# A change to a kernel

A Trainium2 kernel in raw Bass. Each change is traced through the code before it is run; then its result is given, and at the end why.

## The inputs

The reference program's inputs, by name, type and shape:

~~~text
x: float32 [8, 256, 256]
ctx_768: float32 [8, 77, 192]
L0_attn_wq: float32 [256, 1024]
L0_attn_wk_down: float32 [256, 64]
L0_attn_wv_down: float32 [256, 64]
L0_attn_wk_up: float32 [32, 128]
L0_attn_wv_up: float32 [32, 128]
L0_attn_wo: float32 [1024, 256]
L0_xattn_Wq: float32 [256, 256]
L0_xattn_bq: float32 [256]
L0_xattn_Wk: float32 [192, 256]
L0_xattn_bk: float32 [256]
L0_xattn_Wv: float32 [192, 256]
L0_xattn_bv: float32 [256]
L0_xattn_W1: float32 [256, 512]
L0_xattn_b1: float32 [512]
L0_xattn_W2: float32 [512, 256]
L0_xattn_b2: float32 [256]
L0_ffn_w1: float32 [1024, 256]
L0_ffn_b1: float32 [1024]
L0_ffn_w2: float32 [256, 1024]
L0_ffn_b2: float32 [256]
~~~

## The kernel

This version passes the check below. Parts that the changes do not touch are left out, as marked.

~~~python
from contextlib import ExitStack
import numpy as np
import concourse.bass as bass
from concourse import mybir
F32 = mybir.dt.float32
BF16 = mybir.dt.bfloat16
F16 = mybir.dt.float16
ALU = mybir.AluOpType
ACT = mybir.ActivationFunctionType
AX = mybir.AxisListType.X
P = 128
LN_EPS = 1e-5
RMS_EPS = 1e-6
AMAX_EPS = 1e-5
QMAX = 127.0
ROUND32 = 1.5 * 2.0 ** 23
ROUND16 = 1.5 * 2.0 ** 10
MASKED = -1e30
GROUPS = ("sp", "sa", "so", "xp", "xs", "xo", "xm", "f1", "f2", "pro")
ORDER = dict(
    pe="""
        pro.k3.0 pro.v3.0 pro.wq0.0 sp.xT.0 pro.wq1.0 pro.wqk0.0 sp.k.0 pro.wqk1.0 pro.v6.0 sp.q.0 pro.v2.0 sp.v.0
# ... lines 23 to 88 left out
    dve="""
# ... lines 90 to 104 left out
        xm.resid1.1 xs.sb11.2 f2.hq1.0 so.den1.3 so.inv1.3 so.rd1.3 so.y1.3 xs.sb10.2 f1.stat1.1 f1.aggr1.1 f1.cen1.1
        f1.amax1.1 so.den0.3 so.inv0.3 so.rd0.3 so.y0.3 sa.mxA.4 f2.hq0.0 sa.sbA0.4 sa.sbA1.4 sp.stat0.6 sp.stat1.6
        sp.aggr0.6 sp.aggr1.6 so.resid.3 f1.q1.1 f2.out1.0 xp.stat0.3 xp.stat1.3 xp.aggr0.3 xp.aggr1.3 f1.q0.1
        sa.mxB.4 xo.T0.2 xo.inv0.2 xo.u0.2 xo.y0.2 f1.h2.1 f1.h3.1 sa.sbB1.4 xo.T1.2 xo.inv1.2 xo.u1.2 xo.y1.2
        f2.out0.0 sa.sbB0.4 f1.h1.1 f1.h0.1 f2.hmax1.1 xs.mx0.3 f2.hmax0.1 xs.sb01.3 xs.sb00.3 xm.resid1.2 xs.mx1.3
        xs.sb11.3 xm.resid0.2 f1.stat1.2 f1.aggr1.2 f1.cen1.2 f1.amax1.2 xs.sb10.3 f1.stat0.2 f1.aggr0.2 f1.cen0.2
        f1.amax0.2 sp.stat0.7 sp.stat1.7 sp.aggr0.7 sp.aggr1.7 sa.mxA.5 f1.q1.2 f2.hq0.1 so.den1.4 so.inv1.4 so.rd1.4
        so.y1.4 so.den0.4 so.inv0.4 so.rd0.4 so.y0.4 sa.sbA1.5 xo.T0.3 f1.q0.2 sa.sbA0.5 so.resid.4 xp.stat0.4
        xp.stat1.4 xp.aggr0.4 xp.aggr1.4 f2.out0.1 f2.hq1.1 f1.h2.2 xo.inv0.3 xo.u0.3 xo.y0.3 f1.h3.2 xo.T1.3 f1.h0.2
        xo.inv1.3 xo.u1.3 xo.y1.3 sa.mxB.5 f1.h1.2 sa.sbB1.5 sa.sbB0.5 f2.hmax1.2 xs.mx0.4 f2.hmax0.2 f2.out1.1
        xm.resid1.3 xs.sb00.4 xs.sb01.4 xm.resid0.3 f1.stat1.3 f1.aggr1.3 f1.cen1.3 f1.amax1.3 f2.hq0.2 xs.mx1.4
        f1.stat0.3 f1.aggr0.3 f1.cen0.3 f1.amax0.3 xs.sb11.4 xs.sb10.4 so.den0.5 so.inv0.5 so.rd0.5 so.y0.5 sa.mxA.6
        so.den1.5 so.inv1.5 so.rd1.5 so.y1.5 f1.q1.3 xo.T0.4 sa.sbA0.6 f1.q0.3 sa.sbA1.6 so.resid.5 f2.hq1.2
# ... lines 118 to 120 left out
        f1.cen1.4 f1.amax1.4 xs.sb11.5 so.den0.6 so.inv0.6 so.rd0.6 so.y0.6 xs.sb10.5 so.den1.6 so.inv1.6 so.rd1.6
        so.y1.6 f2.hq0.3 f2.out1.2 f1.q1.4 sa.mxA.7 so.resid.6 sa.sbA1.7 f1.q0.4 sa.sbA0.7 xp.stat0.6 xp.stat1.6
        xp.aggr0.6 xp.aggr1.6 f2.out0.2 f2.hq1.3 sa.mxB.7 sa.sbB0.7 xo.T0.5 f1.h0.4 f1.h3.4 f1.h1.4 xo.inv0.5 xo.u0.5
        xo.y0.5 xo.T1.5 f1.h2.4 sa.sbB1.7 f2.hmax0.4 xo.inv1.5 xo.u1.5 xo.y1.5 xs.mx0.6 xm.resid0.5 xs.sb00.6
        f2.hmax1.4 xs.sb01.6 f1.stat0.5 f1.aggr0.5 f1.cen0.5 f1.amax0.5 so.den1.7 so.inv1.7 so.rd1.7 so.y1.7
        f2.out0.3 xs.mx1.6 f1.q0.5 xs.sb11.6 so.den0.7 so.inv0.7 so.rd0.7 so.y0.7 xm.resid1.5 f2.out1.3 xs.sb10.6
        f1.stat1.5 f1.aggr1.5 f1.cen1.5 f1.amax1.5 so.resid.7 f2.hq1.4 xp.stat0.7 xp.stat1.7 xp.aggr0.7 xp.aggr1.7
        f1.q1.5 f2.hq0.4 xo.T0.6 xo.T1.6 f1.h0.5 f1.h1.5 f1.h2.5 xo.inv0.6 xo.u0.6 xo.y0.6 xo.inv1.6 xo.u1.6 xo.y1.6
        f1.h3.5 f2.out0.4 f2.hmax0.5 xs.mx0.7 xs.sb01.7 xs.sb00.7 f2.hq0.5 xm.resid0.6 f1.stat0.6 f1.aggr0.6
        f1.cen0.6 f1.amax0.6 xs.mx1.7 xs.sb10.7 xs.sb11.7 f1.q0.6 xm.resid1.6 xo.T0.7 xo.inv0.7 xo.u0.7 xo.y0.7
        f1.stat1.6 f1.aggr1.6 f1.cen1.6 f1.amax1.6 f1.h0.6 f2.hmax1.5 f1.h1.6 xo.T1.7 f1.q1.6 xo.inv1.7 xo.u1.7
        xo.y1.7 xm.resid0.7 f1.stat0.7 f1.aggr0.7 f1.cen0.7 f1.amax0.7 f2.hq1.5 f1.h3.6 f1.h2.6 f2.hmax0.6 f1.q0.7
        xm.resid1.7 f1.stat1.7 f1.aggr1.7 f1.cen1.7 f1.amax1.7 f2.hq0.6 f2.out1.4 f1.h1.7 f1.h0.7 f2.hmax1.6 f1.q1.7
        f2.out0.5 f2.hmax0.7 f2.hq1.6 f1.h2.7 f1.h3.7 f2.out1.5 f2.hmax1.7 f2.hq0.7 f2.hq1.7 f2.out1.6 f2.out0.6
        f2.out0.7 f2.out1.7
    """,
# ... lines 137 to 168 left out
EMPTIED = {
# ... lines 170 to 227 left out
QUAD_EMPTIED = {
# ... lines 229 to 234 left out
    def __init__(self, sems, of):
        self.sem = sems
        self.count = {}
        for eng, order in ORDER.items():
            mine = [s for s in order.split() if s.split(".")[0] == of]
            for n, s in enumerate(mine):
                _, step, i = s.split(".")
                self.count[eng, step, int(i)] = n + 1
    def after(self, eng, step, i):
        return self.sem[eng], self.count[eng, step, i] if i >= 0 else 0
    def last(self, eng, steps, i):
        return max((self.after(eng, step, i) for step in steps), key=lambda a: a[1])
class Ring:
    def __init__(self, banks, fills):
        self.banks, self.fills = banks, fills
        self.place = {f[:3]: n for n, f in enumerate(fills)}
    def bank(self, of, what, i):
        return self.banks[self.place[of, what, i] % len(self.banks)]
    def emptied(self, of, what, i):
        n = self.place[of, what, i] - len(self.banks)
        return self.fills[n][3] if n >= 0 else None
def head_at(c, r):
    return 4 * (r % 2) + 2 * c + r // 2
def decoder_kernel(nc, x, ctxT, wqT, wkupT, wvupT, wo, wkv, xq, xbq, xk, xv, xw1, xb1, xw2, xb2,
                   fw1T, fb1, fw2T, fb2, ident_c, ident16_c, mask_c, part_c, out):
    B, T, D = x.shape
    M = ctxT.shape[1] // B
    KC = D // P
    TT = T // P
    HS, HX = 8, 16
    L = 32
    DX = D // HX
    FH = fw1T.shape[1]
    FC = FH // P
    MC = xw1.shape[1] // P
    CK = ctxT.shape[0] - P
    Q4 = 4
    Q2 = 2
    NB = T // 32
    SCALE_SA = float(wqT.shape[0] // HS) ** -0.5
    SCALE_XA = float(DX) ** -0.5
# ... lines 276 to 278 left out
    with ExitStack() as ctx:
        def sb(name, shape, dt=F32):
            return ctx.enter_context(nc.sbuf_tensor(name, shape, dt))
        def sem(name):
            return ctx.enter_context(nc.semaphore(name))
# ... lines 284 to 296 left out
        fb2_s = sb("fb2_s", [P, TT, D])
        t1 = sb("t1", [P, KC, FH], BF16)
        t2 = sb("t2", [P, FC, D], BF16)
        kbd = sb("kbd", [P, KC, B, Q2, M])
        vone = sb("vone", [P, B, HX, L])
        ident = sb("ident", [P, P])
        identb = sb("identb", [P, P], BF16)
        identh = sb("identh", [P, P], F16)
        mask2 = sb("mask2", [P, 2 * P], BF16)
        part = sb("part", [P, Q2])
        ones = sb("ones", [P, L])
        onesq = sb("onesq", [P, P])
        mhalf = sb("mhalf", [P, 4])
        junk = sb("junk", [P, 2])
        wsum = sb("wsum", [P, 2])
        wmean = sb("wmean", [P, 2])
        winv = sb("winv", [P, 2])
        a_st = sb("a_st", [P, TT, 6])
        a_mv = sb("a_mv", [P, TT, 2])
        a_ve = sb("a_ve", [P, TT])
        a_rs = sb("a_rs", [P, TT])
        a_xn = sb("a_xn", [P, TT, D])
        a_xT = sb("a_xT", [P, KC, T])
        a_q = [sb(f"a_q{n}", [P, KC, T]) for n in range(2)]
        a_k = [sb(f"a_k{n}", [P, T]) for n in range(2)]
        a_k2 = [sb(f"a_k2{n}", [P, T]) for n in range(2)]
        a_v = [sb(f"a_v{n}", [P, TT, 2 * L]) for n in range(2)]
        a_nmA = sb("a_nmA", [P, 4, KC])
        a_nmB = sb("a_nmB", [P, 4, KC])
        a_sA = sb("a_sA", [P, 4, KC, P])
        a_sB = sb("a_sB", [P, 4, KC, T])
        a_p = sb("a_p", [P, KC, 4, 3, P])
        a_t = sb("a_t", [P, KC, NB, 32])
        a_r = sb("a_r", [P, KC, NB])
        a_rd = sb("a_rd", [P, KC, NB, 32])
        a_y = sb("a_y", [P, KC, T])
        c_st = sb("c_st", [P, TT, 6])
        c_mv = sb("c_mv", [P, TT, 2])
        c_ve = sb("c_ve", [P, TT])
        c_rs = sb("c_rs", [P, TT])
        c_xn = sb("c_xn", [P, TT, D])
        c_xT = sb("c_xT", [P, KC, T])
        c_q = [sb(f"c_q{n}", [P, KC, T]) for n in range(2)]
        c_nm = sb("c_nm", [P, TT, 4, KC * Q2])
        c_s = sb("c_s", [P, TT, 4, KC * Q2, M])
        c_p = sb("c_p", [P, HX, T])
        c_t = sb("c_t", [P, TT, NB, 2, 32])
        c_r = sb("c_r", [P, TT, NB, 2])
        c_u = sb("c_u", [P, TT, NB, 32])
        c_y = sb("c_y", [P, TT, KC, P])
        c_h = sb("c_h", [P, MC, T])
        f_st = sb("f_st", [P, TT, 6])
        f_mv = sb("f_mv", [P, TT, 2])
        f_s = sb("f_s", [P, 16, TT])
        f_hs = sb("f_hs", [P, TT])
        f_c = sb("f_c", [P, TT, D])
        f_q = sb("f_q", [P, TT, D], F16)
        f_qT = sb("f_qT", [P, KC, T], BF16)
        f_h = sb("f_h", [P, TT, FH])
        f_sq = sb("f_sq", [P, TT, FH], BF16)
        f_hq = sb("f_hq", [P, TT, FH], F16)
        f_hT = sb("f_hT", [P, TT, FC, P], BF16)
        f_o = sb("f_o", [P, TT, D])
        wqT_s = c_p[:, 0:HS, :]
        wq_t = a_y
        wo_s = c_p[:, HS:2 * HS, :]
        fw1_s = f_h
        fw2_s = c_s[:, :, :, :, :].rearrange("p a b g m -> p (a b g m)")[:, 0:FC * D].rearrange("p (c d) -> p c d", d=D)
        ctxa = sb("ctxa", [P, B * M])
        ctxb = sb("ctxb", [CK, B * M])
        xk_a = sb("xk_a", [P, D])
        xk_b = sb("xk_b", [CK, D])
        xv_a = f_o[:, 0, :]
        xv_b = f_o[0:CK, 1, :]
        quad = ctx.enter_context(nc.psum_tensor("quad", [P, 4, 512], F32))
        banks = [ctx.enter_context(nc.psum_tensor(f"bank{n}", [P, 512], F32)) for n in range(4)]
        engines = ["pe", "act", "dve", "pool"]
        st = {g: Steps({e: sem(f"{g}_{e}") for e in engines}, g) for g in GROUPS}
        sp_, sa, so, xp, xs, xo, xm, f1, f2, pro = (st[g] for g in ("sp", "sa", "so", "xp", "xs", "xo", "xm", "f1", "f2", "pro"))
        out_sem = [sem(f"out_done{t}") for t in range(TT)]
        ld_x0, ld_x1, ld_xr, ld_qk, ld_kv, ld_vo, ld_id, ld_cst, ld_ctx, ld_xa, ld_f1, ld_f2, ld_fb = (
            sem(n) for n in ("ld_x0", "ld_x1", "ld_xr", "ld_qk", "ld_kv", "ld_vo", "ld_id", "ld_cst", "ld_ctx", "ld_xa", "ld_f1", "ld_f2", "ld_fb"))
        ld_up = sem("ld_up")
        ld_q = [sem(f"ld_q{c}") for c in range(KC)]
        ld_xv = sem("ld_xv")
        LD_QK, LD_VO, LD_CST, LD_CTX, LD_XV, LD_XA, LD_FB = 2, 2, 4, 4, 2, 7, 2
        def fills(table):
            tensor = [s.split(".") for s in ORDER["pe"].split()]
            return [(of, what, int(i), st[of].last(*table[of, what], int(i))) for of, what, i in tensor if (of, what) in table]
        ring, quads = Ring(banks, fills(EMPTIED)), Ring([quad], fills(QUAD_EMPTIED))
        def bank(of, what, i=0):
            return ring.bank(of, what, i)
        def element(step):
            def of(i, *which):
                if 0 <= i < B:
                    step(i, *which)
            return of
        def xtile(i, t):
            return xres[:, i * TT + t, :]
        def xbatch(i):
            return xres[:, i * TT:(i + 1) * TT, :]
        def flat(t):
            return t[:, :, :].rearrange("p a b -> p (a b)")
        KH = B * M // 2
        def group(r):
            return head_at(0, r) // 4
        block = ctx.enter_context(nc.Block())
        @block.sync
        def _(sp):
            sp.dma_start(xres[:, 0:TT, :], xin[:, 0:TT, :]).then_inc(ld_x0, 16)
            sp.dma_start(ctxa[:, :], ctxT[0:P, :]).then_inc(ld_ctx, 16)
            sp.dma_start(ctxb[:, :], ctxT[P:P + CK, :]).then_inc(ld_ctx, 16)
            sp.dma_start(xk_a[:, :], xk[0:P, :]).then_inc(ld_ctx, 16)
            sp.dma_start(xk_b[:, :], xk[P:P + CK, :]).then_inc(ld_ctx, 16)
            sp.dma_start(xv_a, xv[0:P, :]).then_inc(ld_xv, 16)
            sp.dma_start(xv_b, xv[P:P + CK, :]).then_inc(ld_xv, 16)
            sp.dma_start(wkup_s[:, :], wkupT).then_inc(ld_up, 16)
            for c in range(KC):
                sp.dma_start(wqT_s[:, 4 * c:4 * c + 4, :], wqT[4 * c * P:4 * (c + 1) * P, :].rearrange("(h p) d -> p h d", p=P)).then_inc(ld_q[c], 16)
            sp.dma_start(xres[:, TT:2 * TT, :], xin[:, TT:2 * TT, :]).then_inc(ld_x1, 16)
            sp.dma_start(wvup_s[:, :], wvupT).then_inc(ld_vo, 16)
            sp.dma_start(wo_s[:, :, :], wo.rearrange("(h p) d -> p h d", p=P)).then_inc(ld_vo, 16)
            sp.dma_start(xq_s[:, :, :], xq.rearrange("(c p) d -> p c d", p=P)).then_inc(ld_xa, 16)
            sp.dma_start(xbq_s[:, :], xbq).then_inc(ld_xa, 16)
            sp.dma_start(xres[:, 2 * TT:, :], xin[:, 2 * TT:, :]).then_inc(ld_xr, 16)
            sp.dma_start(fw1_s[:, :, :], fw1T.rearrange("(c p) d -> p c d", p=P)).then_inc(ld_f1, 16)
            sp.dma_start(fw2_s, fw2T.rearrange("(c p) d -> p c d", p=P)).then_inc(ld_f2, 16)
            sp.dma_start(xw1_s[:, :, :], xw1.rearrange("(c p) d -> p c d", p=P)).then_inc(ld_xa, 16)
            sp.dma_start(xb1_s[:, :], xb1).then_inc(ld_xa, 16)
            sp.dma_start(xw2_s[:, :, :], xw2.rearrange("(c p) d -> p c d", p=P)).then_inc(ld_xa, 16)
            for t in range(TT):
                sp.dma_start(xb2_s[:, t, :], xb2.to_broadcast([P, D])).then_inc(ld_xa, 16)
            sp.dma_start(fb1_s[:, :], fb1.to_broadcast([P, FH])).then_inc(ld_fb, 16)
            sp.dma_start(fb2_s[:, :, :], fb2.to_broadcast([P, TT * D]).rearrange("p (t d) -> p t d", t=TT)).then_inc(ld_fb, 16)
            for i in range(B):
                for t in range(TT):
                    sp.wait_ge(*f2.after("dve", f"out{t}", i))
                    sp.dma_start(xout[:, i * TT + t, :], f_o[:, t, :]).then_inc(out_sem[t], 16)
            for t in range(TT):
                sp.wait_ge(out_sem[t], 16 * B)
        @block.gpsimd
        def _(pool):
            def inv_sigma(g, i, mv, ve, rs):
                pool.wait_ge(*g.after("dve", "aggr1", i))
                nc.gpsimd.tensor_scalar(ve[:, :], mv[:, :, 1], LN_EPS, 1.0, ALU.add, ALU.mult).then_inc(g.sem["pool"], 1)
                pool.wait_ge(*g.after("pool", "veps", i))
                nc.gpsimd.tensor_tensor(rs[:, :], ve[:, :], mhalf[:, 0:TT], op=ALU.pow).then_inc(g.sem["pool"], 1)
            def normalise(g, i, mv, rs, xn):
                pool.wait_ge(*g.after("pool", "rstd", i))
                pool.wait_ge(*g.after("pe", "xT", i - 1))
                for t in range(TT):
                    nc.gpsimd.tensor_scalar(xn[:, t, :], xtile(i, t), mv[:, t, 0:1], rs[:, t:t + 1],
                                            ALU.subtract, ALU.mult).then_inc(g.sem["pool"], 1)
            @element
            def sp_rstd(i):
                inv_sigma(sp_, i, a_mv, a_ve, a_rs)
            @element
            def sp_norm(i):
                normalise(sp_, i, a_mv, a_rs, a_xn)
            @element
            def xp_rstd(i):
                inv_sigma(xp, i, c_mv, c_ve, c_rs)
            @element
            def xp_norm(i):
                normalise(xp, i, c_mv, c_rs, c_xn)
            @element
            def xp_b2(i):
                if i == 0:
                    pool.wait_ge(ld_xa, 16 * LD_XA)
                pool.wait_ge(*xp.after("pool", "norm1", i))
                nc.gpsimd.tensor_tensor(xbatch(i), xbatch(i), xb2_s[:, :, :], op=ALU.add).then_inc(xp.sem["pool"], 1)
            def s(n):
                return f_s[:, n, :]
            def s1(n, t):
                return f_s[:, n, t:t + 1]
            @element
            def f1_quant(i, t):
                F = f1.sem["pool"]
                pool.wait_ge(*f1.after("dve", f"amax{t}", i))
                pool.wait_ge(*f1.after("pool", f"sc{t}", i - 1))
                nc.gpsimd.tensor_scalar(s1(0, t), f_mv[:, t, 1:2], 1.0 + RMS_EPS, LN_EPS * RMS_EPS, ALU.mult, ALU.add).then_inc(F, 1)
                pool.wait_ge(*f1.after("pool", f"var{t}", i))
                nc.gpsimd.tensor_tensor(s1(1, t), s1(0, t), mhalf[:, 0:1], op=ALU.pow).then_inc(F, 1)
                pool.wait_ge(*f1.after("pool", f"rr{t}", i))
                nc.gpsimd.tensor_tensor(s1(3, t), s1(2, t), s1(1, t), op=ALU.mult).then_inc(F, 1)
                pool.wait_ge(*f1.after("pool", f"t{t}", i))
                nc.gpsimd.tensor_scalar(s1(4, t), s1(3, t), AMAX_EPS, 1.0 / QMAX, ALU.max, ALU.mult).then_inc(F, 1)
                pool.wait_ge(*f1.after("pool", f"am{t}", i))
                nc.gpsimd.tensor_tensor(s1(5, t), s1(4, t), mhalf[:, TT:TT + 1], op=ALU.pow).then_inc(F, 1)
                pool.wait_ge(*f1.after("pool", f"inv{t}", i))
                pool.wait_ge(*f1.after("dve", f"q{t}", i - 1))
                nc.gpsimd.tensor_tensor(s1(6, t), s1(5, t), s1(1, t), op=ALU.mult).then_inc(F, 1)
            @element
            def f1_scale(i, t):
                if i == 0:
                    pool.wait_ge(*pro.after("dve", "wmean", 0))
                pool.wait_ge(*f1.after("pool", f"am{t}", i))
                for n in range(2 * t, 2 * t + 2):
                    pool.wait_ge(*f1.after("dve", f"h{n}", i - 1))
                nc.gpsimd.tensor_scalar(s1(7, t), s1(4, t), wmean[:, 0:1], 1.0, ALU.mult, ALU.mult).then_inc(f1.sem["pool"], 1)
            @element
            def f1_b2(i):
                if i == 0:
                    pool.wait_ge(ld_fb, 16 * LD_FB)
                for t in range(TT):
                    pool.wait_ge(*f1.after("dve", f"cen{t}", i))
                nc.gpsimd.tensor_tensor(xbatch(i), xbatch(i), fb2_s[:, :, :], op=ALU.add).then_inc(f1.sem["pool"], 1)
            @element
            def f2_rms(i, t):
                F = f2.sem["pool"]
                pool.wait_ge(*f2.after("act", f"ssq{t}", i))
                pool.wait_ge(*f2.after("pool", f"hqs{t}", i - 1))
                nc.gpsimd.tensor_scalar(s1(9, t), s1(8, t), 1.0 / FH, RMS_EPS, ALU.mult, ALU.add).then_inc(F, 1)
                pool.wait_ge(*f2.after("pool", f"ms{t}", i))
                nc.gpsimd.tensor_tensor(s1(10, t), s1(9, t), mhalf[:, 0:1], op=ALU.pow).then_inc(F, 1)
            @element
            def f2_quant(i, t):
                F = f2.sem["pool"]
# ... lines 515 to 526 left out
            def f2_scale(i, t):
                pool.wait_ge(*f2.after("pool", f"ham{t}", i))
                pool.wait_ge(*f2.after("dve", f"out{t}", i - 1))
                nc.gpsimd.tensor_scalar(f_hs[:, t:t + 1], s1(13, t), wmean[:, 1:2], 1.0, ALU.mult, ALU.mult).then_inc(f2.sem["pool"], 1)
            def pro_ones():
                nc.gpsimd.memset(vone[:, :, :, :], 1.0).then_inc(pro.sem["pool"], 1)
            def pro_ternary(n, w, t):
                pool.wait_ge(*pro.after("dve", f"rnd{n}", 0))
                nc.gpsimd.tensor_scalar(w, w, -ROUND32, 1.0, ALU.add, ALU.mult).then_inc(pro.sem["pool"], 1)
                pool.wait_ge(*pro.after("pool", f"int{n}", 0))
                nc.gpsimd.tensor_scalar(t[:, :, :], w, 1.0, -1.0, ALU.min, ALU.max).then_inc(pro.sem["pool"], 1)
            def pro_t1():
                pro_ternary(0, fw1_s[:, :, :], t1)
            def pro_t2():
                pro_ternary(1, fw2_s, t2)
# ... lines 542 to 676 left out
        def _(act):
            def copied(g, of, what, i, dst, width=512):
                act.wait_ge(*g.after("pe", what, i))
                nc.scalar.activation(dst, bank(of, what, i)[:, 0:width], ACT.Copy).then_inc(g.sem["act"], 1)
            @element
            def sp_xT(i):
                act.wait_ge(*sp_.after("pe", "q", i - 1))
                act.wait_ge(*sp_.after("pe", "k", i - 1))
                copied(sp_, "sp", "xT", i, flat(a_xT))
            @element
            def sp_q(i):
                act.wait_ge(*sa.after("pe", "suA", i - 2))
                act.wait_ge(*sa.after("pe", "suB", i - 2))
                copied(sp_, "sp", "q", i, flat(a_q[i % 2]))
            @element
            def sp_k(i):
                act.wait_ge(*sa.after("pe", "suA", i - 2))
                act.wait_ge(*sa.after("pe", "suB", i - 2))
                act.wait_ge(*sp_.after("pe", "v", i - 2))
                copied(sp_, "sp", "k", i, a_k[i % 2][:, :], T)
                nc.scalar.activation(a_k2[i % 2][2 * L:P, :], bank("sp", "k", i)[0:2 * L, 0:T], ACT.Copy).then_inc(sp_.sem["act"], 1)
            @element
            def sp_v(i):
                for c in range(KC):
                    act.wait_ge(*so.after("pe", f"pv{c}", i - 2))
                copied(sp_, "sp", "v", i, flat(a_v[i % 2]), TT * 2 * L)
            @element
            def sa_exp(i, u, n):
                act.wait_ge(*sa.after("pe", f"tr{u}{n}", i))
                for c in range(KC):
                    act.wait_ge(*so.after("pe", f"pv{c}", i - 1))
                src = bank("sa", f"tr{u}{n}", i)
                if u == "A":
                    dst = a_p[:, :, 2 * n:2 * n + 2, 0, :].rearrange("p c r t -> p r c t")
                    src = src[:, :].rearrange("p (r c t) -> p r c t", r=2, c=KC)
                else:
                    dst = a_p[:, :, n, 1:3, :]
                    src = src[:, :].rearrange("p (c k t) -> p c k t", c=KC, k=2)
                nc.scalar.activation(dst, src, ACT.Exp, scale=SCALE_SA).then_inc(sa.sem["act"], 1)
            @element
            def xp_xT(i):
                act.wait_ge(*xp.after("pe", "q", i - 1))
                copied(xp, "xp", "xT", i, flat(c_xT))
            @element
            def xp_q(i):
                if i == 0:
                    act.wait_ge(ld_xa, 16 * LD_XA)
                act.wait_ge(*xp.after("pe", "q", i))
                for qt in range(TT):
                    act.wait_ge(*xs.after("pe", f"su{qt}", i - 2))
                for c in range(KC):
                    nc.scalar.activation(c_q[i % 2][:, c, :], bank("xp", "q", i)[:, c * T:(c + 1) * T], ACT.Identity,
                                         bias=xbq_s[:, c:c + 1]).then_inc(xp.sem["act"], 1)
            @element
            def xs_exp(i, qt, j):
                act.wait_ge(*xs.after("pe", f"tr{qt}{j}", i))
                act.wait_ge(*xo.after("pe", f"pv{qt}", i - 1))
                if i == 0:
                    act.wait_ge(*pro.after("pe", "wvo", 0))
                nc.scalar.activation(c_p[0:M, :, qt * P:(qt + 1) * P].rearrange("p (c j g) t -> p c j g t", c=KC, g=Q2)[:, :, j, :, :],
                                     bank("xs", f"tr{qt}{j}", i)[0:M, :].rearrange("p (c g t) -> p c g t", c=KC, g=Q2),
                                     ACT.Exp, scale=SCALE_XA).then_inc(xs.sem["act"], 1)
            @element
            def xm_relu(i, t):
                act.wait_ge(*xm.after("pe", f"w1{t}", i))
                act.wait_ge(*xm.after("pe", f"w2{t}", i - 1))
                for m in range(MC):
                    nc.scalar.activation(c_h[:, m, t * P:(t + 1) * P], bank("xm", f"w1{t}", i)[:, m * P:(m + 1) * P], ACT.Relu,
                                         bias=xb1_s[:, m:m + 1]).then_inc(xm.sem["act"], 1)
            @element
            def f1_qT(i, t):
                act.wait_ge(*f1.after("pe", f"qT{t}", i))
                for n in range(2 * t, 2 * t + 2):
                    act.wait_ge(*f1.after("pe", f"l1_{n}", i - 1))
                nc.scalar.activation(f_qT[:, :, t * P:(t + 1) * P], bank("f1", f"qT{t}", i)[:, 0:P].bitcast(F16).rearrange("p (c t) -> p c t", c=KC),
                                     ACT.Copy, bias=-ROUND16).then_inc(f1.sem["act"], 1)
            @element
            def f1_pre(i):
                if i == 0:
                    act.wait_ge(*pro.after("pool", "mhalf1", 0))
                act.wait_ge(*f1.after("act", "pre", i - 1))
                nc.scalar.activation(junk[:, 0:1], mhalf[:, 0:1], ACT.Gelu).then_inc(f1.sem["act"], 1)
            @element
            def f2_pre(i):
                if i == 0:
                    act.wait_ge(*pro.after("pool", "mhalf1", 0))
                act.wait_ge(*f2.after("act", "pre", i - 1))
                nc.scalar.activation(junk[:, 1:2], mhalf[:, 0:1], ACT.Exp).then_inc(f2.sem["act"], 1)
            @element
            def f1_gelu(i, t):
                act.wait_ge(*f1.after("dve", f"h{2 * t}", i))
                act.wait_ge(*f1.after("dve", f"h{2 * t + 1}", i))
                nc.scalar.activation(f_h[:, t, :], f_h[:, t, :], ACT.Gelu).then_inc(f1.sem["act"], 1)
            @element
            def f2_ssq(i, t):
                act.wait_ge(*f2.after("pool", f"ms{t}", i - 1))
                act.wait_ge(*f1.after("act", f"gelu{t}", i))
                act.wait_ge(*f2.after("act", f"ssq{t}", i - 1))
                nc.scalar.activation(f_sq[:, t, :], f_h[:, t, :], ACT.Square, accum_out=f_s[:, 8, t:t + 1]).then_inc(f2.sem["act"], 1)
            @element
            def f2_hT(i, t):
                act.wait_ge(*f2.after("pe", f"hT{t}", i))
                act.wait_ge(*f2.after("pe", f"l2{t}", i - 1))
                nc.scalar.activation(f_hT[:, t, :, :].rearrange("p c t -> p (c t)"), bank("f2", f"hT{t}", i)[:, :].bitcast(F16),
                                     ACT.Copy, bias=-ROUND16).then_inc(f2.sem["act"], 1)
            def pro_wq(c):
                act.wait_ge(*pro.after("pe", f"wq{c}", 0))
                nc.scalar.activation(wq_t[:, c, :], bank("pro", f"wq{c}")[:, 0:D], ACT.Copy).then_inc(pro.sem["act"], 1)
            def pro_wqk(c):
                act.wait_ge(*pro.after("pe", f"wqk{c}", 0))
                nc.scalar.activation(wqk[:, :, c * P:(c + 1) * P], bank("pro", f"wqk{c}")[:, 0:D].rearrange("p (m n) -> p m n", m=KC),
                                     ACT.Copy).then_inc(pro.sem["act"], 1)
            def pro_wvo():
                act.wait_ge(*pro.after("pe", "wvo", 0))
                nc.scalar.activation(flat(wvo), bank("pro", "wvo")[:, :], ACT.Copy).then_inc(pro.sem["act"], 1)
            def pro_k(n):
                c, hb = divmod(n, 2)
                act.wait_ge(ld_cst, 16 * LD_CST)
                act.wait_ge(*pro.after("pe", f"k{n}", 0))
                for j in range(Q2):
                    nc.scalar.activation(kbd[:, c, hb * B // 2:(hb + 1) * B // 2, j, :],
                                         bank("pro", f"k{n}")[:, 0:KH].rearrange("p (b m) -> p b m", m=M), ACT.Copy,
                                         scale=part[:, j:j + 1]).then_inc(pro.sem["act"], 1)
# ... lines 800 to 803 left out
            act.dma_start(mask2[:, :], mask_c.bitcast(BF16)).then_inc(ld_cst, 16)
            act.dma_start(identh[:, :], ident16_c[1].bitcast(F16)).then_inc(ld_cst, 16)
            pro_k(3)
            pro_wq(0)
# ... lines 808 to 1071 left out
        def _(dve):
            def statistics(g, i, stt, mv):
                for t in range(TT):
                    nc.vector.bn_stats(stt[:, t, :], xtile(i, t)).then_inc(g.sem["dve"], 1)
                for t in range(TT):
                    dve.wait_ge(*g.after("dve", f"stat{t}", i))
                    nc.vector.bn_aggr(mv[:, t, :], stt[:, t, :]).then_inc(g.sem["dve"], 1)
            @element
            def sp_ln(i):
                if i == 0:
                    dve.wait_ge(ld_x0, 16)
                if i == 1:
                    dve.wait_ge(ld_x1, 16)
                if i == 2:
                    dve.wait_ge(ld_xr, 16)
                dve.wait_ge(*sp_.after("pool", "norm1", i - 1))
                statistics(sp_, i, a_st, a_mv)
            def score_tiles(u):
                return (a_nmA, a_sA, P) if u == "A" else (a_nmB, a_sB, T)
            @element
            def sa_max(i, u):
                nm, s, w = score_tiles(u)
                dve.wait_ge(*sa.after("pe", f"su{u}", i))
                for e in range(2):
                    dve.wait_ge(*sa.after("dve", f"sb{u}{e}", i - 1))
                nc.vector.tensor_reduce(nm[:, :, :], quad[:, :, 0:KC * w].rearrange("p r (c m) -> p r c m", c=KC),
                                        axis=AX, op=ALU.max, negate=True).then_inc(sa.sem["dve"], 1)
            @element
            def sa_sub(i, u, e):
                nm, s, w = score_tiles(u)
                r = slice(2 * e, 2 * e + 2)
                for n in ([e] if u == "A" else [2 * e, 2 * e + 1]):
                    dve.wait_ge(*sa.after("pe", f"tr{u}{n}", i - 1))
                dve.wait_ge(*sa.after("dve", f"mx{u}", i))
                nc.vector.tensor_tensor(s[:, r, :, :], quad[:, r, 0:KC * w].rearrange("p r (c m) -> p r c m", c=KC),
                                        nm[:, r, :].unsqueeze(3).to_broadcast([P, 2, KC, w]), op=ALU.add).then_inc(sa.sem["dve"], 1)
            @element
            def so_y(i, c):
                O = so.sem["dve"]
# ... lines 1111 to 1121 left out
            def residual(g, of, use, i):
                dve.wait_ge(*g.after("pe", use, i))
                nc.vector.tensor_tensor(xbatch(i), bank(of, use, i)[:, :].rearrange("p (t d) -> p t d", t=TT), xbatch(i), op=ALU.add).then_inc(g.sem["dve"], 1)
            @element
            def so_resid(i):
                dve.wait_ge(*sp_.after("pool", "norm1", i))
                residual(so, "so", "wo", i)
            @element
            def xp_ln(i):
                dve.wait_ge(*so.after("dve", "resid", i))
                dve.wait_ge(*xp.after("pool", "norm1", i - 1))
                statistics(xp, i, c_st, c_mv)
            @element
            def xs_max(i, qt):
                dve.wait_ge(*xs.after("pe", f"su{qt}", i))
                for e in range(2):
                    dve.wait_ge(*xs.after("dve", f"sb{qt}{e}", i - 1))
                nc.vector.tensor_reduce(c_nm[:, qt, :, :], quad[:, :, 0:Q4 * M].rearrange("p j (g m) -> p j g m", m=M),
                                        axis=AX, op=ALU.max, negate=True).then_inc(xs.sem["dve"], 1)
            @element
            def xs_sub(i, qt, e):
                j = slice(2 * e, 2 * e + 2)
                if i == 0:
                    dve.wait_ge(*pro.after("pool", "t2", 0))
                for n in range(2 * e, 2 * e + 2):
                    dve.wait_ge(*xs.after("pe", f"tr{qt}{n}", i - 1))
                dve.wait_ge(*xs.after("dve", f"mx{qt}", i))
                nc.vector.tensor_tensor(c_s[:, qt, j, :, :], quad[:, j, 0:Q4 * M].rearrange("p j (g m) -> p j g m", m=M),
                                        c_nm[:, qt, j, :].unsqueeze(3).to_broadcast([P, 2, Q4, M]), op=ALU.add).then_inc(xs.sem["dve"], 1)
            @element
            def xo_T(i, qt):
                dve.wait_ge(*xo.after("pe", f"pv{qt}", i))
                dve.wait_ge(*xo.after("dve", f"u{qt}", i - 1))
                nc.vector.transpose(c_t[:, qt, :, :, :].rearrange("p b e t -> p (b e t)"), bank("xo", f"pv{qt}", i)[:, :]).then_inc(xo.sem["dve"], 1)
            @element
            def xo_y(i, qt):
                O = xo.sem["dve"]
                dve.wait_ge(*xo.after("dve", f"T{qt}", i))
                nc.vector.reciprocal(c_r[:, qt, :, :], c_t[:, qt, :, :, DX]).then_inc(O, 1)
                dve.wait_ge(*xo.after("dve", f"inv{qt}", i))
                nc.vector.tensor_tensor(c_u[:, qt, :, :].rearrange("p b (e d) -> p b e d", e=2), c_t[:, qt, :, :, 0:DX],
                                        c_r[:, qt, :, :].unsqueeze(3).to_broadcast([P, NB, 2, DX]), op=ALU.mult).then_inc(O, 1)
                dve.wait_ge(*xo.after("dve", f"u{qt}", i))
                dve.wait_ge(*xm.after("pe", f"w1{qt}", i - 1))
                nc.vector.transpose(c_y[:, qt, :, :].rearrange("p c t -> p (c t)"), c_u[:, qt, :, :].rearrange("p b t -> p (b t)")).then_inc(O, 1)
            @element
            def xm_resid(i, t):
                dve.wait_ge(*xp.after("pool", "xb2", i))
                dve.wait_ge(*xm.after("pe", f"w2{t}", i))
                nc.vector.tensor_tensor(xtile(i, t), bank("xm", f"w2{t}", i)[:, 0:D], xtile(i, t), op=ALU.add).then_inc(xm.sem["dve"], 1)
            @element
            def f1_ln(i, t):
                F = f1.sem["dve"]
                dve.wait_ge(*xm.after("dve", f"resid{t}", i))
                dve.wait_ge(*f1.after("dve", f"cen{t}", i - 1))
                dve.wait_ge(*f1.after("pool", f"var{t}", i - 1))
                nc.vector.bn_stats(f_st[:, t, :], xtile(i, t)).then_inc(F, 1)
                dve.wait_ge(*f1.after("dve", f"stat{t}", i))
                nc.vector.bn_aggr(f_mv[:, t, :], f_st[:, t, :]).then_inc(F, 1)
                dve.wait_ge(*f1.after("dve", f"aggr{t}", i))
                dve.wait_ge(*f1.after("dve", f"q{t}", i - 1))
                nc.vector.tensor_scalar(f_c[:, t, :], xtile(i, t), f_mv[:, t, 0:1], None, ALU.subtract).then_inc(F, 1)
                dve.wait_ge(*f1.after("dve", f"cen{t}", i))
                dve.wait_ge(*f1.after("pool", f"t{t}", i - 1))
                nc.vector.tensor_reduce(f_s[:, 2, t:t + 1], f_c[:, t, :], axis=AX, op=ALU.max, apply_absolute_value=True).then_inc(F, 1)
            @element
            def f1_q(i, t):
                dve.wait_ge(*f1.after("pool", f"qs{t}", i))
                dve.wait_ge(*f1.after("pe", f"qT{t}", i - 1))
                nc.vector.tensor_scalar(f_q[:, t, :], f_c[:, t, :], f_s[:, 6, t:t + 1], ROUND16, ALU.mult, ALU.add).then_inc(f1.sem["dve"], 1)
            @element
            def f1_h(i, n):
                t, hf = divmod(n, 2)
                if i == 0:
                    dve.wait_ge(ld_fb, 16 * LD_FB)
                    dve.wait_ge(*pro.after("pool", "t1", 0))
                dve.wait_ge(*f1.after("pool", f"sc{t}", i))
                dve.wait_ge(*f2.after("dve", f"hq{t}", i - 1))
                dve.wait_ge(*f1.after("pe", f"l1_{n}", i))
                nc.vector.scalar_tensor_tensor(f_h[:, t, hf * 512:(hf + 1) * 512], bank("f1", f"l1_{n}", i)[:, :],
                                               f_s[:, 7, t:t + 1], fb1_s[:, hf * 512:(hf + 1) * 512],
                                               ALU.mult, ALU.add).then_inc(f1.sem["dve"], 1)
            @element
            def f2_hmax(i, t):
                dve.wait_ge(*f2.after("pool", f"ht{t}", i - 1))
                dve.wait_ge(*f1.after("act", f"gelu{t}", i))
                nc.vector.tensor_reduce(f_s[:, 11, t:t + 1], f_h[:, t, :], axis=AX, op=ALU.max, apply_absolute_value=True).then_inc(f2.sem["dve"], 1)
            @element
            def f2_hq(i, t):
                dve.wait_ge(*f2.after("pool", f"hqs{t}", i))
                dve.wait_ge(*f2.after("act", f"ssq{t}", i))
                dve.wait_ge(*f2.after("pe", f"hT{t}", i - 1))
                nc.vector.tensor_scalar(f_hq[:, t, :], f_h[:, t, :], f_s[:, 15, t:t + 1], ROUND16, ALU.mult, ALU.add).then_inc(f2.sem["dve"], 1)
            @element
            def f2_out(i, t):
                dve.wait_ge(*f1.after("pool", "fb2", i))
                dve.wait_ge(*f2.after("pe", f"l2{t}", i))
                dve.wait_ge(*f2.after("pool", f"hsc{t}", i))
                if i:
                    dve.wait_ge(out_sem[t], 16 * i)
                else:
                    for b in range(B):
                        dve.wait_ge(*pro.after("pe", f"v{b}", 0))
                nc.vector.scalar_tensor_tensor(f_o[:, t, :], bank("f2", f"l2{t}", i)[:, 0:D], f_hs[:, t:t + 1],
                                               xtile(i, t), ALU.mult, ALU.add).then_inc(f2.sem["dve"], 1)
            def pro_abs():
                dve.wait_ge(ld_f1, 16)
                nc.vector.tensor_reduce(wsum[:, 0:1], fw1_s[:, :, :].rearrange("p c d -> p (c d)"), axis=AX, op=ALU.add, apply_absolute_value=True).then_inc(pro.sem["dve"], 1)
                dve.wait_ge(ld_f2, 16)
                nc.vector.tensor_reduce(wsum[:, 1:2], fw2_s.rearrange("p c d -> p (c d)"), axis=AX, op=ALU.add, apply_absolute_value=True).then_inc(pro.sem["dve"], 1)
            def pro_mean():
                dve.wait_ge(*pro.after("pe", "wsum", 0))
                nc.vector.tensor_scalar(wmean[:, :], bank("pro", "wsum")[:, 0:2], 1.0 / (D * FH), AMAX_EPS, ALU.mult, ALU.max).then_inc(pro.sem["dve"], 1)
                dve.wait_ge(*pro.after("dve", "wmean", 0))
                nc.vector.reciprocal(winv[:, :], wmean[:, :]).then_inc(pro.sem["dve"], 1)
            def pro_round(n):
                w = fw2_s if n else fw1_s[:, :, :]
                dve.wait_ge(*pro.after("dve", "winv", 0))
                nc.vector.tensor_scalar(w, w, winv[:, n:n + 1], ROUND32, ALU.mult, ALU.add).then_inc(pro.sem["dve"], 1)
            def pro_v(b):
                dve.wait_ge(*pro.after("pool", "vone", 0))
                dve.wait_ge(*pro.after("pe", f"v{b}", 0))
                nc.vector.tensor_copy(vone[0:M, b, :, 0:DX], bank("pro", f"v{b}")[0:M, 0:D].rearrange("p (h d) -> p h d", d=DX)).then_inc(pro.sem["dve"], 1)
            nc.vector.memset(ones[:, :], 1.0).then_inc(pro.sem["dve"], 1)
            nc.vector.memset(onesq[:, :], 1.0).then_inc(pro.sem["dve"], 1)
            sp_ln(0)
            pro_v(3)
            pro_v(6)
            sp_ln(1)
            pro_v(2)
            sa_max(0, "A")
            pro_v(0)
            sa_sub(0, "A", 1)
            sa_sub(0, "A", 0)
            pro_v(7)
            sp_ln(2)
            sa_max(0, "B")
            pro_v(1)
            sa_sub(0, "B", 0)
            sa_sub(0, "B", 1)
            pro_v(5)
            pro_abs()
            sp_ln(3)
            so_y(0, 1)
            so_y(0, 0)
            sa_max(1, "A")
            pro_mean()
            sa_sub(1, "A", 1)
            so_resid(0)
            xp_ln(0)
            sa_sub(1, "A", 0)
            pro_round(0)
            pro_round(1)
            sa_max(1, "B")
# ... lines 1276 to 1555 left out
        def _(pe):
            mm = nc.tensor.matmul
            def free(of, what, i=0):
                w = ring.emptied(of, what, i)
                if w is not None:
                    pe.wait_ge(*w)
            def transposes(dst, xn):
                for c in range(KC):
                    for t in range(TT):
                        last = nc.tensor.transpose(dst[:, c * T + t * P:c * T + (t + 1) * P], xn[:, t, c * P:(c + 1) * P], ident[:, :])
                return last
            def project(dst, w, xT):
                for m in range(KC):
                    for c in range(KC):
                        last = mm(dst[:, m * T:(m + 1) * T], w[:, c, m * P:(m + 1) * P], xT[:, c, :], start=c == 0, stop=c == KC - 1)
                return last
            def out_proj(dst, y, w, n):
                for t in range(TT):
                    for c in range(n):
                        last = mm(dst[:, t * D:(t + 1) * D], y[:, c, t * P:(t + 1) * P], w[:, c, :], start=c == 0, stop=c == n - 1)
                return last
            @element
            def sp_xT(i):
                if i == 0:
                    pe.wait_ge(ld_id, 16)
                pe.wait_ge(*sp_.after("pool", "norm1", i))
                free("sp", "xT", i)
                transposes(bank("sp", "xT", i), a_xn).then_inc(sp_.sem["pe"], 1)
            @element
            def sp_q(i):
                if i == 0:
                    pe.wait_ge(*pro.after("act", "wqk0", 0))
                    pe.wait_ge(*pro.after("act", "wqk1", 0))
                pe.wait_ge(*sp_.after("act", "xT", i))
                free("sp", "q", i)
                project(bank("sp", "q", i), wqk, a_xT).then_inc(sp_.sem["pe"], 1)
            @element
            def sp_k(i):
                if i == 0:
                    pe.wait_ge(ld_kv, 16)
                pe.wait_ge(*sp_.after("act", "xT", i))
                free("sp", "k", i)
                for c in range(KC):
                    last = mm(bank("sp", "k", i)[:, 0:T], wkv_s[:, c, 0:P], a_xT[:, c, :], start=c == 0, stop=c == KC - 1)
                last.then_inc(sp_.sem["pe"], 1)
            @element
            def sp_v(i):
                free("sp", "v", i)
                pe.wait_ge(*sp_.after("act", "k", i))
                dst, vT = bank("sp", "v", i), a_k[i % 2]
                for t in range(TT):
                    last = nc.tensor.transpose(dst[:, t * 2 * L:(t + 1) * 2 * L], vT[2 * L:P, t * P:(t + 1) * P], ident[2 * L:P, 2 * L:P])
                last.then_inc(sp_.sem["pe"], 1)
            @element
            def sa_scores(i, u):
# ... lines 1611 to 1623 left out
                for r in range(4):
                    if u == "A":
                        last = mm(dst[r][:, 0:KC * P], identb[:, :], mask2[:, :], start=False, stop=True)
                    else:
                        last = mm(dst[r].rearrange("p (c k t) -> p c k t", c=KC, k=2)[:, :, 1, :], identb[:, :],
                                  mask2[:, :].rearrange("p (c t) -> p c t", c=KC), start=False, stop=True)
                last.then_inc(sa.sem["pe"], 1)
            @element
            def sa_tr(i, u, n):
                free("sa", f"tr{u}{n}", i)
                dst = bank("sa", f"tr{u}{n}", i)
                if u == "A":
                    pe.wait_ge(*sa.after("dve", f"sbA{n}", i))
                    src = [a_sA[:, 2 * n + r, c, :] for r in range(2) for c in range(KC)]
                else:
                    pe.wait_ge(*sa.after("dve", f"sbB{n // 2}", i))
                    src = [a_sB[:, n, c, k * P:(k + 1) * P] for c in range(KC) for k in range(2)]
                for b in range(4):
                    last = nc.tensor.transpose(dst[:, b * P:(b + 1) * P], src[b], ident[:, :])
                last.then_inc(sa.sem["pe"], 1)
# ... lines 1644 to 1662 left out
            def so_wo(i):
                free("so", "wo", i)
                if i == 0:
                    pe.wait_ge(*pro.after("act", "wvo", 0))
                for c in range(KC):
                    pe.wait_ge(*so.after("dve", f"y{c}", i))
                out_proj(bank("so", "wo", i), a_y, wvo, KC).then_inc(so.sem["pe"], 1)
            @element
            def xp_xT(i):
                free("xp", "xT", i)
                pe.wait_ge(*xp.after("pool", "norm1", i))
                transposes(bank("xp", "xT", i), c_xn).then_inc(xp.sem["pe"], 1)
            @element
            def xp_q(i):
                free("xp", "q", i)
                if i == 0:
                    pe.wait_ge(ld_xa, 16 * LD_XA)
                pe.wait_ge(*xp.after("act", "xT", i))
                project(bank("xp", "q", i), xq_s, c_xT).then_inc(xp.sem["pe"], 1)
            @element
            def xs_scores(i, qt):
# ... lines 1684 to 1690 left out
                for c in range(KC):
                    for j in range(4):
                        r = slice(j * 32, (j + 1) * 32)
                        last = mm(dst[j][:, c * Q2 * M:(c + 1) * Q2 * M], c_q[i % 2][r, c, qt * P:(qt + 1) * P],
                                  kbd[r, c, i, :, :].rearrange("p g m -> p (g m)"), start=True, stop=True)
                last.then_inc(xs.sem["pe"], 1)
            @element
            def xs_tr(i, qt, j):
                free("xs", f"tr{qt}{j}", i)
                pe.wait_ge(*xs.after("dve", f"sb{qt}{j // 2}", i))
                dst = bank("xs", f"tr{qt}{j}", i)
                for g in range(Q4):
                    last = nc.tensor.transpose(dst[0:M, g * P:(g + 1) * P], c_s[:, qt, j, g, :], ident[:, :])
                last.then_inc(xs.sem["pe"], 1)
            @element
            def xo_pv(i, qt):
                free("xo", f"pv{qt}", i)
                pe.wait_ge(*pro.after("dve", f"v{i}", 0))
                for j in range(4):
                    pe.wait_ge(*xs.after("act", f"ex{qt}{j}", i))
                dst = bank("xo", f"pv{qt}", i)[:, :].rearrange("p (c b e t) -> p c e b t", c=KC, e=2, t=32)
                for c in range(KC):
                    for e in range(2):
                        for j in range(4):
                            h = 8 * c + 2 * j + e
                            last = mm(dst[j * L:(j + 1) * L, c, e, :, :], vone[0:M, i, h, :], c_p[0:M, h, qt * P:(qt + 1) * P], start=True, stop=True)
                last.then_inc(xo.sem["pe"], 1)
            @element
            def xm_w1(i, t):
                free("xm", f"w1{t}", i)
                pe.wait_ge(*xo.after("dve", f"y{t}", i))
                for m in range(MC):
                    for c in range(KC):
                        last = mm(bank("xm", f"w1{t}", i)[:, m * P:(m + 1) * P], xw1_s[:, c, m * P:(m + 1) * P], c_y[:, t, c, :], start=c == 0, stop=c == KC - 1)
                last.then_inc(xm.sem["pe"], 1)
            @element
            def xm_w2(i, t):
                free("xm", f"w2{t}", i)
                for m in range(MC):
                    pe.wait_ge(*xm.after("act", f"relu{t}{m}", i))
                for m in range(MC):
                    last = mm(bank("xm", f"w2{t}", i)[:, 0:D], c_h[:, m, t * P:(t + 1) * P], xw2_s[:, m, :], start=m == 0, stop=m == MC - 1)
                last.then_inc(xm.sem["pe"], 1)
            @element
            def f1_qT(i, t):
                free("f1", f"qT{t}", i)
                pe.wait_ge(*f1.after("dve", f"q{t}", i))
                q16 = bank("f1", f"qT{t}", i)[:, 0:P].bitcast(F16)
                for c in range(KC):
                    last = nc.tensor.transpose(q16[:, c * P:(c + 1) * P], f_q[:, t, c * P:(c + 1) * P], identh[:, :])
                last.then_inc(f1.sem["pe"], 1)
            @element
            def f1_l1(i, n):
                free("f1", f"l1_{n}", i)
                if i == 0:
                    pe.wait_ge(*pro.after("pool", "t1", 0))
                t, hf = divmod(n, 2)
                pe.wait_ge(*f1.after("act", f"qT{t}", i))
                for c in range(KC):
                    last = mm(bank("f1", f"l1_{n}", i)[:, :], f_qT[:, c, t * P:(t + 1) * P], t1[:, c, hf * 512:(hf + 1) * 512], start=c == 0, stop=c == KC - 1)
                last.then_inc(f1.sem["pe"], 1)
            @element
            def f2_hT(i, t):
                free("f2", f"hT{t}", i)
                pe.wait_ge(*f2.after("dve", f"hq{t}", i))
                h16 = bank("f2", f"hT{t}", i)[:, :].bitcast(F16)
                for c in range(FC):
                    last = nc.tensor.transpose(h16[:, c * P:(c + 1) * P], f_hq[:, t, c * P:(c + 1) * P], identh[:, :])
                last.then_inc(f2.sem["pe"], 1)
            @element
            def f2_l2(i, t):
                free("f2", f"l2{t}", i)
                if i == 0:
                    pe.wait_ge(*pro.after("pool", "t2", 0))
                pe.wait_ge(*f2.after("act", f"hT{t}", i))
                for c in range(FC):
                    last = mm(bank("f2", f"l2{t}", i)[:, 0:D], f_hT[:, t, c, :], t2[:, c, :], start=c == 0, stop=c == FC - 1)
                last.then_inc(f2.sem["pe"], 1)
            def pro_wq(c):
                pe.wait_ge(ld_up, 16)
                pe.wait_ge(ld_q[c], 16)
                free("pro", f"wq{c}")
                for r in range(4):
                    last = mm(bank("pro", f"wq{c}")[r * L:(r + 1) * L, 0:D], wkup_s[:, :], wqT_s[:, 4 * c + r, :], start=True, stop=True)
                last.then_inc(pro.sem["pe"], 1)
            def pro_wqk(c):
                pe.wait_ge(ld_id, 16)
                pe.wait_ge(*pro.after("act", f"wq{c}", 0))
                free("pro", f"wqk{c}")
                for m in range(KC):
                    last = nc.tensor.transpose(bank("pro", f"wqk{c}")[:, m * P:(m + 1) * P], wq_t[:, c, m * P:(m + 1) * P], ident[:, :])
                last.then_inc(pro.sem["pe"], 1)
            def pro_wvo():
                pe.wait_ge(ld_vo, 16 * LD_VO)
                free("pro", "wvo")
                for c in range(KC):
                    for r in range(4):
                        last = mm(bank("pro", "wvo")[r * L:(r + 1) * L, c * D:(c + 1) * D], wvup_s[:, :], wo_s[:, head_at(c, r), :], start=True, stop=True)
                last.then_inc(pro.sem["pe"], 1)
            def pro_k(n):
                c, hb = divmod(n, 2)
                pe.wait_ge(ld_ctx, 16 * LD_CTX)
                free("pro", f"k{n}")
                dst = bank("pro", f"k{n}")
                mm(dst[:, 0:KH], xk_a[:, c * P:(c + 1) * P], ctxa[:, hb * KH:(hb + 1) * KH], start=True, stop=False)
                mm(dst[:, 0:KH], xk_b[:, c * P:(c + 1) * P], ctxb[:, hb * KH:(hb + 1) * KH], start=False, stop=True).then_inc(pro.sem["pe"], 1)
            def pro_v(b):
                pe.wait_ge(ld_ctx, 16 * LD_CTX)
                pe.wait_ge(ld_xv, 16 * LD_XV)
                free("pro", f"v{b}")
                dst = bank("pro", f"v{b}")
                mm(dst[0:M, 0:D], ctxa[:, b * M:(b + 1) * M], xv_a, start=True, stop=False)
                mm(dst[0:M, 0:D], ctxb[:, b * M:(b + 1) * M], xv_b, start=False, stop=True).then_inc(pro.sem["pe"], 1)
            def pro_sum():
                pe.wait_ge(*pro.after("dve", "wabs1", 0))
                free("pro", "wsum")
                mm(bank("pro", "wsum")[:, 0:2], onesq[:, :], wsum[:, :], start=True, stop=True).then_inc(pro.sem["pe"], 1)
            pro_k(3)
            pro_v(3)
# ... lines 1810 to 2169 left out
def constants(L=32):
    def bf16(a):
        return (a.astype(np.float32).view(np.uint32) >> 16).astype(np.uint16)
    i = np.arange(P)
    ident = np.eye(P, dtype=np.float32)
    ident16 = np.stack([bf16(ident), ident.astype(np.float16).view(np.uint16)])
    maskq = np.where(i[None, :] > i[:, None], MASKED, 0.0)
    mask = np.concatenate([maskq] * 2, axis=1)
    part = np.stack([(i // (L // 2)) % 2 == a for a in range(2)], axis=1).astype(np.float32)
    return dict(ident_c=ident, ident16_c=ident16, mask_c=bf16(mask), part_c=part)
def kernel(x, ctx_768, L0_attn_wq, L0_attn_wk_down, L0_attn_wv_down, L0_attn_wk_up, L0_attn_wv_up, L0_attn_wo,
# ... lines 2181 to 2184 left out
    def a(v):
        return np.asarray(v)
    B, M, C = ctx_768.shape
    L = 32
# ... lines 2189 to 2201 left out
    for name, v in arrays.items():
        v = np.ascontiguousarray(v)
        feeds[f"in_{name}"] = v
        args.append(nc.dram_tensor(f"in_{name}", v.shape, mybir.dt.from_np(v.dtype), kind="ExternalInput").ap())
    out = nc.dram_tensor("out", x.shape, F32, kind="ExternalOutput").ap()
# ... lines 2207 to 2210 left out
~~~

## The check

Each version is built for the chip and then run in the instruction-level simulator with its race detector on. The run must end, and the outputs must be finite and agree with the reference within bounds. A version can fail by a data race, a semaphore race, a deadlock, NaN or inf, wrong values, a read of memory that it has not written, or a refusal by the build. The simulator fills memory that was never written with NaN and refuses most reads of bytes that still belong to an earlier tile.

## Change 1, to the kernel above

~~~diff
--- before.py
+++ after.py
@@ -356,6 +356,8 @@
         f_sq = sb("f_sq", [P, TT, FH], BF16)
         f_hq = sb("f_hq", [P, TT, FH], F16)
         f_hT = sb("f_hT", [P, TT, FC, P], BF16)
+        f_hT2 = sb("f_hT2", [P, TT, FC, P], F16)
+        ld_tr = sem("ld_tr")
         f_o = sb("f_o", [P, TT, D])
         wqT_s = c_p[:, 0:HS, :]
         wq_t = a_y
@@ -428,6 +430,10 @@
                 sp.dma_start(xb2_s[:, t, :], xb2.to_broadcast([P, D])).then_inc(ld_xa, 16)
             sp.dma_start(fb1_s[:, :], fb1.to_broadcast([P, FH])).then_inc(ld_fb, 16)
             sp.dma_start(fb2_s[:, :, :], fb2.to_broadcast([P, TT * D]).rearrange("p (t d) -> p t d", t=TT)).then_inc(ld_fb, 16)
+            sp.wait_ge(*f2.after("dve", "hq0", 0))
+            for c in range(FC):
+                sp.dma_start(f_hT2[:, 0, c, :], f_hq[:, 0, c * P:(c + 1) * P], transpose=True).then_inc(ld_tr, 16)
+            sp.wait_ge(ld_tr, 16 * FC)
             for i in range(B):
                 for t in range(TT):
                     sp.wait_ge(*f2.after("dve", f"out{t}", i))
~~~

### Trace

1. Hunk 1 adds an SBUF buffer `f_hT2` of shape `[P, TT, FC, P]` in F16 and a semaphore `ld_tr`. Hunk 2, on the sync queue after the `fb2_s` load and before the output loop, adds a wait on `f2.after("dve", "hq0", 0)`, then FC transposing DMAs from `f_hq[:, 0, ...]` into `f_hT2[:, 0, ...]` that increment `ld_tr`, then a wait for `16 * FC`.

2. Sizes. `f1_h` covers each FH row with halves of 512, so FH = 1024 and FC = 8. T is 256, since TT is 2. `f_hT2` takes 2·8·128·2 = 4096 bytes per partition. The full SBUF total cannot be formed, because the declarations in lines 284 to 296 are left out. Growth is small, so this stays a minor residual risk.

3. Is the transposing DMA legal? The issuer is `sp`, a hardware-descriptor queue. The dtype is F16 (two bytes), the destination is SBUF, the source is [128, 128] with 128 partitions (a multiple of 16), and each destination slice starts at c·256 bytes within the tile, so the stride keeps 32-byte alignment if the tile's base has it. The Trainium skill's DMA page asks for these things: a HWDGE issuer, a two-byte dtype, an SBUF destination and aligned starts. No printed line breaks them. All eight transposes are on one stream, so the two-stream corruption does not arise from the printed lines.

4. Is the source written before it is read? The writer is `nc.vector.tensor_scalar(f_hq[:, t, :], ...)` in `f2_hq(0, 0)`, which increments the f2 dve semaphore on completion. The sync wait takes the count of `hq0.0` in the dve order, so c = 0 reads columns 0..127, c = 3 reads 384..511 and c = 7 reads 896..1023, all written. The destination is read by nobody, and its eight slices are disjoint.

5. Can `ld_tr` be met ambiguously? Eight DMAs add 16 each, reaching 128, and the only wait is for 128, the full sum. No partial value is used, so an early share from another transfer cannot satisfy it.

6. Can the sync queue stall for ever? `hq0.0` needs `hqs0`, `ssq0` and the loads in front of it, and every load issued by sync precedes the new wait. The first operation that needs sync's later progress is `f2_out(1, t)`, through `dve.wait_ge(out_sem[t], 16 * i)`. `hq0.0` stands before that in the dve order. The transposes then complete and the output loop runs, so there is no cycle.

7. Who overwrites `f_hq[:, 0, :]`, and does that writer wait for the transposes? The next writer is `f2_hq(1, 0)`. Its waits are `f2.after("pool", "hqs0", 1)`, `f2.after("act", "ssq0", 1)` and `f2.after("pe", "hT0", 0)`. The last covers the PE's read of the same tile, not the DMA's. None names `ld_tr`.

8. Is there an indirect path? Only `sp.wait_ge(ld_tr, 16 * FC)` observes the transposes. After it, sync exports progress only through the output DMAs on `out_sem`. On the compute side those are awaited by `f2_out` for i ≥ 1. In the dve order, `f2.hq0.1` stands in the line beginning `f1.amax0.2 sp.stat0.7`, ahead of `f2.out0.1` and `f2.out1.1`. The earlier `f2.out1.0` and `f2.out0.0` take the `else` branch and wait on `pro` v steps, not on `out_sem`. So no instruction before `hq0.1` on dve has seen the transposes end.

9. Could Pool, Act or PE carry the order? Their chains into `hqs0.1`, `ssq0.1` and `hT0.0` go back to dve, pool, act and pe semaphores. The sync queue increments only load semaphores issued earlier, `ld_tr` and `out_sem`. The left-out part of `f2_quant` would need a wait on `ld_tr`, a name this diff introduces, or on `out_sem`; the diff adds none there. So the eight DMA reads of `f_hq[:, 0, :]` and the vector write of `hq0.1` are unordered.

10. Later trips: `hq0.2` stands after `f2.out0.1`, whose `out_sem[0]` wait follows the transposes, so it is ordered. `hq1.*` touches t = 1, which the transposes do not read. The PE read in `f2_hT(0, 0)` is read beside read.

11. Weighing: the one fault is the missing write-after-read order between the transposes of batch 0 and `f2_hq(1, 0)`. The outputs do not use `f_hT2`, so values would stay right even if the race occurred, and the time gap may be long, but nothing orders the pair. The forecast is that the race detector reports it.

Verdict before the run: it fails with a data race (chance of passing: 12 in 100).

### Result

The version failed with a data race.

~~~text
RaceCondition: Single-core race (core 0)
WRITE(f_hq) without proper synchronization with prior op READ(f_hq) that updates ld_tr to 16, but this WRITE only waited on ld_tr >= 0. The prior op is SDMA packets on HWDGE queue of SP (qSPDynamicHW) engines 0,1,2,3,4,5,6,7,8,9,10,11,12,13,14,15 (#25 on engine 0).
Prior Instruction I-78 :  SP DmaTransposeAnt wait:S[f2_dve]>=4 out=[dt.float16@f_hT2_set:[[2048, 128], [1, 128]]] in=[dt.float16@f_hq_set:[[2048, 128], [1, 128]]] tile_src_rows=16 tile_src_cols=128  update:S[ld_tr]+=16
Current Instruction I-2577 : DVE TensorScalarPtr wait:S[f2_pe]>=3 out=[dt.float16@f_hq_set:[[2048, 128], [1, 1024]]] in=[dt.float32@f_h_set:[[2048, 128], [1, 1024]], dt.float32@f_s_set+30:[[32, 128], [1, 1]], 1536] op0=AluOpType.mult reverse0=False op1=AluOpType.add reverse1=False apply_transpose=False is_tensor_scalar_addr=False is_scalar_tensor_tensor=False is_tensor_tensor_scan=False negate_second_output=False  update:S[f2_dve]++1
~~~

## Trying a fix

Step 7 found this. The READ is I-78, the first transpose, raising `ld_tr` to 16; the WRITE is I-2577, `f2_hq(1, 0)`, whose `f2_pe` wait for 3 covers only PE's read. The repair must make that write wait for all eight transposes.

~~~diff
--- before.py
+++ after.py
@@ -1218,4 +1218,6 @@
                 dve.wait_ge(*f2.after("act", f"ssq{t}", i))
                 dve.wait_ge(*f2.after("pe", f"hT{t}", i - 1))
+                if i == 1 and t == 0:
+                    dve.wait_ge(ld_tr, 16 * FC)
                 nc.vector.tensor_scalar(f_hq[:, t, :], f_h[:, t, :], f_s[:, 15, t:t + 1], ROUND16, ALU.mult, ALU.add).then_inc(f2.sem["dve"], 1)
             @element
~~~

The wait for `16 * FC`, which is 128, is the sum of all eight transposes, so every read ends before `f2_hq(1, 0)` writes. Later vector writes follow it in queue order. Deadlock is excluded because the transposes need only `hq0.0` and earlier loads, both ahead of the new wait. No later increment touches `ld_tr`. The remaining risk is a fault hidden behind this race, such as in the transposes themselves or in left-out lines. Chance of passing: 90 in 100.

The patched version passed the check.

The passing run confirms that the added wait orders `f2_hq(1, 0)` after the transposes and brings no deadlock or second fault; the patched version was not run on a chip. The patch cures the fault with no more order than needed, since that write covers the columns of all eight reads. It gives up the overlap of that write with the transposes. `hq1` needs no such wait, because only t = 0 is transposed.

## Why change 1 failed

The rule is that an overwrite by a compute engine must be ordered, directly or through a chain, after the completion of every outstanding DMA that reads the bytes. It rests on the race message and on the Trainium skill's DMA page, by which only the full count shows that a DMA is done. Before the change PE was the printed reader of `f_hq`, so the `hT` wait sufficed.

On a chip the unordered overwrite is real and could corrupt `f_hT2`, but nothing reads that buffer, so the outputs would be unharmed (not run).

The trace in hindsight. The forecast before the first run was right. Steps 7 and 8 decided it, and both hold: the waits of the next writer leave the DMA out, and no vector step ahead of it passes the order on. The sizes and the sum in steps 2 and 5 hold when recounted.

Step 9 rested partly on the left-out part of `f2_quant`, and step 2 left the SBUF total open. The runs settle both: a program was built and simulated, and no wait on `ld_tr` reached the write until the patch added one. They also settle step 3's legality doubt as far as the build and the simulator go, since the patched version passed with the eight transposes in place. The chip stays not run.

To carry over. When a DMA is added that reads a buffer which a compute engine rewrites later, check that the next writer is ordered, directly or through a chain, after that DMA's completion; a wait on the issuing queue orders what follows there, and another engine's work only once that engine waits, directly or through a chain, for something that follows it, as `hq0.2` does through `out_sem[0]`.
